# A change to a kernel

A Trainium2 kernel in raw Bass. Each change is traced through the code before it is run; then its result is given, and at the end why.

## The inputs

From the reference program:

~~~python
kernel_name = 'mk_xattn_ffn_d4_seqx_r8_2e6fd9'
~~~

The reference program's inputs, by name, type and shape:

~~~text
x: float32 [16, 128, 128]
ctx_1024: float32 [16, 128, 128]
mask_BxS2_bk0: bool [16, 128]
L0_xattn_wq: float32 [128, 128]
L0_xattn_bq: float32 [128]
L0_xattn_wk: float32 [128, 128]
L0_xattn_bk: float32 [128]
L0_xattn_wv: float32 [128, 128]
L0_xattn_bv: float32 [128]
L0_xattn_wo: float32 [128, 128]
L0_xattn_bo: float32 [128]
L0_ffn_w_r1: float32 [128, 32]
L0_ffn_b_r1: float32 [32]
L0_ffn_w_r2: float32 [32, 8]
L0_ffn_b_r2: float32 [8]
L0_ffn_w_h1: float32 [128, 32]
L0_ffn_b_h1: float32 [32]
L0_ffn_w_h2: float32 [32, 1]
L0_ffn_b_h2: float32 [1]
L0_ffn_expert_w1: float32 [8, 256, 64]
L0_ffn_expert_b1: float32 [8, 64]
L0_ffn_expert_w2: float32 [8, 64, 384]
L0_ffn_expert_b2: float32 [8, 384]
L0_ffn_w_s1: float32 [256, 64]
L0_ffn_b_s1: float32 [64]
L0_ffn_w_s2: float32 [64, 384]
L0_ffn_b_s2: float32 [384]
L0_ffn_shared_weight: float32 []
L0_ffn_w_f1: float32 [128, 256]
L0_ffn_b_f1: float32 [256]
L0_ffn_w_f2: float32 [256, 128]
L0_ffn_b_f2: float32 [128]
L0_ffn_integration_weight: float32 [128]
L0_ffn_mu: float32 [128]
L1_xattn_Wq: float32 [128, 128]
L1_xattn_bq: float32 [128]
L1_xattn_Wk: float32 [128, 128]
L1_xattn_bk: float32 [128]
L1_xattn_Wv: float32 [128, 128]
L1_xattn_bv: float32 [128]
L1_xattn_Wo: float32 [128, 128]
L1_xattn_bo: float32 [128]
L1_xattn_w1: float32 [64, 3]
L1_xattn_b1: float32 [64]
L1_xattn_w2: float32 [64, 64]
L1_xattn_b2: float32 [64]
L1_xattn_w3: float32 [1, 64]
L1_xattn_b3: float32 [1]
L1_ffn_router_w: float32 [128, 14]
L1_ffn_w1: float32 [14, 128, 256]
L1_ffn_b1: float32 [14, 256]
L1_ffn_w2: float32 [14, 256, 128]
L1_ffn_b2: float32 [14, 128]
L2_xattn_Wq1: float32 [128, 128]
L2_xattn_Wk1: float32 [128, 128]
L2_xattn_Wv1: float32 [128, 128]
L2_xattn_Wq2: float32 [128, 128]
L2_xattn_Wk2: float32 [128, 128]
L2_xattn_Wv2: float32 [128, 128]
L2_xattn_fc1_w: float32 [128, 128]
L2_xattn_fc1_b: float32 [128]
L2_xattn_fc2_w: float32 [128, 128]
L2_xattn_fc2_b: float32 [128]
L2_xattn_ln1_g: float32 [128]
L2_xattn_ln1_b: float32 [128]
L2_xattn_ln2_g: float32 [128]
L2_xattn_ln2_b: float32 [128]
L2_xattn_ln3_g: float32 [128]
L2_xattn_ln3_b: float32 [128]
L2_ffn_w_q: float32 [2048, 128]
L2_ffn_keys: float32 [8, 32, 2, 128]
L2_ffn_expert_down: float32 [1024, 128]
L2_ffn_expert_up: float32 [1024, 128]
L2_ffn_norm_w: float32 [128]
L3_xattn_Wq: float32 [128, 128]
L3_xattn_Wk: float32 [128, 128]
L3_xattn_Wv: float32 [128, 128]
L3_xattn_Wo: float32 [128, 128]
L3_xattn_bo: float32 [128]
L3_ffn_weight: float32 [128, 128]
L3_ffn_gate_w: float32 [8, 128]
L3_ffn_lora_U: float32 [8, 16, 128]
L3_ffn_lora_V: float32 [8, 128, 16]
~~~

## The kernel

This version passes the check below. Parts that the changes do not touch are left out, as marked.

~~~python
import concourse.bass as bass
from concourse import mybir
from contextlib import ExitStack, contextmanager
import math
F32 = mybir.dt.float32
BF16 = mybir.dt.bfloat16
U8 = mybir.dt.uint8
U32 = mybir.dt.uint32
ALU = mybir.AluOpType
ACT = mybir.ActivationFunctionType
AX = mybir.AxisListType
B, S, D = 16, 128, 128
NH, HD = 16, 8
P = 128
T = 2
# ... lines 16 to 18 left out
J = 2
ROW_MAX, ROW_MASK = 8, 10
SCORE_SCALE = float(HD) ** -0.5
# ... lines 22 to 25 left out
CH = 512
NCH = B * S // CH
@contextmanager
def cleared_semaphores(nc):
    taken = []
    def new_semaphore(name):
        taken.append(nc.alloc_semaphore(name=name))
# ... lines 33 to 36 left out
class Banks:
    def __init__(self, names, banks, filled, freed):
        self.place = {}
        self.per_pass = [0] * len(banks)
        for n, name in enumerate(names):
            k = n % len(banks)
            self.place[name] = (k, self.per_pass[k])
            self.per_pass[k] += 1
        self.banks, self.filled, self.freed = banks, filled, freed
    def bank(self, name):
        return self.banks[self.place[name][0]]
    def _value(self, name, i):
        k, n = self.place[name]
        return k, i * self.per_pass[k] + n + 1
    def wait_free(self, pe, name, i):
        k, value = self._value(name, i)
        pe.wait_ge(self.freed[k], value)
    def fill(self, ins, name):
        ins.then_inc(self.filled[self.place[name][0]], 1)
    def wait_filled(self, eng, name, i):
        k, value = self._value(name, i)
        eng.wait_ge(self.filled[k], value)
    def free(self, ins, name):
        ins.then_inc(self.freed[self.place[name][0]], 1)
    def wait_freed(self, eng, name, i):
        k, value = self._value(name, i)
        eng.wait_ge(self.freed[k], value + 1)
class Chain:
    def __init__(self, eng, sem, per_pass):
        self.eng, self.sem, self.per_pass = eng, sem, per_pass
# ... lines 67 to 89 left out
    def scale(self, pool, first, last, rms=False, step=1):
# ... lines 91 to 99 left out
class RowNorm:
    ON_ACT = (3, 7, 11)
    def __init__(self, nc, m, new_semaphore, tag, xn, banks, away, rms_gain=None):
# ... lines 103 to 107 left out
        self.xn_made_act = new_semaphore(f"{tag}_xn_made_act")
# ... lines 109 to 125 left out
        self.row_stats.scale(pool, RowStats.KNOWN, B, rms=self.rms_gain is not None).then_inc(self.rstd_made, 1)
# ... lines 127 to 162 left out
    x, xnT, identity = m["x"], m["xnT"], m["identity"]
    with cleared_semaphores(nc) as new_semaphore, ExitStack() as ctx:
        def sem(name):
            return new_semaphore(f"{tag}_{name}")
# ... lines 167 to 199 left out
def cross_attention(nc, m, w, tag, meanwhile, masked_keys=False, causal=False, first=None, keys=None):
    if first is not None:
        first_layernorm(nc, m, tag + "_ln", first)
    x, xnT, ctxT, identity = m["x"], m["xnT"], m["ctxT"], m["identity"]
    kinds = range(2 * T) if keys is None else range(T, 2 * T)
    KINDS, AHEAD = len(kinds), 5 if keys is None else T
    with cleared_semaphores(nc) as new_semaphore, ExitStack() as ctx:
        def sb(name, shape):
            return ctx.enter_context(nc.sbuf_tensor(f"{tag}_{name}", shape, F32))
        def ps(name, shape):
            return ctx.enter_context(nc.psum_tensor(f"{tag}_{name}", shape, F32))
        def sem(name):
            return new_semaphore(f"{tag}_{name}")
# ... lines 213 to 401 left out
        def _(act):
            def store(n):
                i, kind, t = n // KINDS, kinds[n % KINDS], n % T
                batches, source = slice(4 * i, 4 * i + 4), projection_bank(n)[:, :, :]
                act.wait_ge(projected, n + 1)
                if kind >= T:
                    nc.scalar.activation(q_all[:, batches, t, :], source, ACT.Identity, bias=w["bq"][:, t:t + 1]) \
                        .then_inc(stored, 1)
                elif masked_keys:
                    if i >= 2:
                        act.wait_ge(k_expanded, T * J * (i - 1))
                    nc.scalar.activation(k_plain[i % 2][:, t, :, :], source, ACT.Identity, bias=w["bk"][:, t:t + 1]) \
                        .then_inc(stored, 1)
            def exponentials(c, half):
# ... lines 416 to 419 left out
                nc.scalar.activation(probs[c % 2][:, 2 * pair:2 * pair + 2], scores2[:, :, :, :, :], ACT.Exp,
                                     scale=SCORE_SCALE).then_inc(exp_done, 1)
            def store_o(c):
                act.wait_ge(pv_done, c + 1)
                nc.scalar.copy(o[:, :, :], o_ps[c % 2][:, 0:T, :]).then_inc(o_stored, 1)
            def store_flat(c):
                act.wait_ge(o_flipped, c + 1)
                nc.scalar.copy(o_flat[:, :], o_ps[c % 2][:, 0, :]).then_inc(flat_stored, 1)
# ... lines 428 to 448 left out
        def _(dve):
# ... lines 450 to 459 left out
            def store_v(c):
# ... lines 461 to 464 left out
                V.tensor_tensor(v[c % 2][:, :, 0::2, 0:HD], side_ps[:, 1, :].rearrange(heads, j=J, d=HD),
                                w["bv"][:, :].rearrange(heads, j=J, d=HD), ALU.add).then_inc(v_stored, 1)
# ... lines 467 to 496 left out
def tempered_attention(nc, m, w, tag, meanwhile):
    x, xnT, ctxT, identity = m["x"], m["xnT"], m["ctxT"], m["identity"]
    KINDS, AHEAD = 4, 5
    PARTS = ((0, 12), (12, B))
    with cleared_semaphores(nc) as new_semaphore, ExitStack() as ctx:
        def sb(name, shape):
            return ctx.enter_context(nc.sbuf_tensor(f"{tag}_{name}", shape, F32))
        def ps(name, shape):
            return ctx.enter_context(nc.psum_tensor(f"{tag}_{name}", shape, F32))
        def sem(name):
            return new_semaphore(f"{tag}_{name}")
# ... lines 508 to 517 left out
        room = squares[1].rearrange("p g j t s -> p (g j t) s")
# ... lines 519 to 595 left out
        def _(pe):
# ... lines 597 to 723 left out
            def project_v(c):
# ... lines 725 to 728 left out
                mm(side_ps[:, 0, :], ctxT[:, c, :], w["wv"][:, :], start=True, stop=True).then_inc(v_projected, 1)
# ... lines 730 to 794 left out
        def _(act):
            A = nc.scalar.activation
            def store(n):
                i, kind, t = n // KINDS, n % KINDS, n % T
                fours, source = slice(4 * i, 4 * i + 4), projection_bank(n)[:, :, :]
                act.wait_ge(projected, n + 1)
                if kind >= T:
                    A(q_all[:, fours, t, :], source, ACT.Identity, bias=w["bq"][:, t:t + 1]).then_inc(stored, 1)
                else:
                    for j in range(J):
                        ins = A(k_heads[:, fours, t, j, :], source, ACT.Identity,
                                scale=m["parity"][:, j:j + 1], bias=w["bkj"][:, T * j + t:T * j + t + 1])
                    ins.then_inc(stored, 1)
# ... lines 808 to 814 left out
            def store_sums(c):
# ... lines 816 to 818 left out
                nc.scalar.copy(sums[:, :], sums_ps[c % 2][:, 0, :]).then_inc(sums_stored, 1)
# ... lines 820 to 831 left out
            def hidden(part):
                width = NH * (PARTS[part][1] - PARTS[part][0])
                act.wait_ge(multiplied, 4 * part + 2)
                A(h1[:, heads(part)], net_ps[0:64, 256:256 + width], ACT.Gelu, bias=w["b1"][:, 0:1]).then_inc(moved, 1)
                act.wait_ge(multiplied, 4 * part + 3)
                A(h2[:, heads(part)], net_ps[0:64, 64:64 + width], ACT.Gelu, bias=w["b2"][:, 0:1]).then_inc(moved, 1)
# ... lines 838 to 841 left out
            def tempered_exponentials(c, pair):
# ... lines 843 to 845 left out
                A(probs[c % 2][:, 2 * pair:2 * pair + 2], scores[pair][:, :, :, :, :], ACT.Exp).then_inc(tempered_exped, 1)
            def store_flat(c):
# ... lines 848 to 850 left out
                nc.scalar.copy(o_flat[c % 2], o_ps[c % 2][:, 0, :]).then_inc(flat_stored, 1)
# ... lines 852 to 886 left out
        def _(dve):
# ... lines 888 to 904 left out
            def sum_rows(n):
                fours = slice(4 * (n // 2), 4 * (n // 2) + 4)
                if n % 2:
                    norm.wait_stored(dve, n // 2)
                    V.tensor_reduce(x_sums[:, fours], xnT[:, fours, :], AX.X, ALU.add).then_inc(rows_summed, 1)
                else:
                    V.tensor_reduce(ctx_sums[:, fours], ctxT[:, fours, :], AX.X, ALU.add).then_inc(rows_summed, 1)
# ... lines 912 to 942 left out
            def temper_queries(i):
                rows = q_all[:, 4 * i:4 * i + 4, :, :].rearrange("p b t s -> p (b t) s")
                factor = temper[:, 4 * i:4 * i + 4, :].rearrange("p b t -> p (b t)")
                V.tensor_tensor(rows, rows, factor.unsqueeze(2).broadcast_to([P, 4 * T, S]), ALU.mult).then_inc(q_tempered, 1)
            def store_v(c):
# ... lines 948 to 951 left out
                V.tensor_tensor(v[c % 2][:, :, 0::2, 0:HD], side_ps[:, 0, :].rearrange(by_head, j=J, d=HD),
                                w["bv"][:, :].rearrange(by_head, j=J, d=HD), ALU.add).then_inc(v_stored, 1)
# ... lines 954 to 1015 left out
def refine_experts(nc, m, w, tag, meanwhile):
    E, PAIRS, ITERS, DT = 8, 4, 2, 0.1
    ALPHA, BETA, GATE = range(3)
# ... lines 1019 to 1048 left out
    x, xnT, identity = m["x"], m["xnT"], m["identity"]
# ... lines 1050 to 1052 left out
        for n, (it, c) in enumerate(CONTROLS):
            for g, (r, part) in enumerate(PARTS[it]):
                yield n, it, c, g, r, part
    with cleared_semaphores(nc) as new_semaphore, ExitStack() as ctx:
        def sb(name, shape, dt=F32):
            return ctx.enter_context(nc.sbuf_tensor(f"{tag}_{name}", shape, dt))
        def sem(name):
            return new_semaphore(f"{tag}_{name}")
        def ps(name):
            return ctx.enter_context(nc.psum_tensor(f"{tag}_{name}", [P, CH], F32))
        def pair(name, shape, dt=F32):
# ... lines 1064 to 1087 left out
        work = Banks(names, [ps(f"work{k}") for k in range(2)],
                     [sem(f"work_filled{k}") for k in range(2)], [sem(f"work_freed{k}") for k in range(2)])
# ... lines 1090 to 1137 left out
            def mm(out, lhs, rhs, start=True, stop=True):
                return nc.tensor.matmul(out, lhs, rhs, start=start, stop=stop)
# ... lines 1140 to 1243 left out
        def _(act):
            own = Chain(act, act_step, 0)
            A = nc.scalar.activation
# ... lines 1247 to 1288 left out
            A(sw_tanh[:, :], w["shared_weight"][:, :], ACT.Tanh, scale=0.5).then_inc(sw_made, 1)
            for i in range(NCH):
                norm.act(act, i)
            for n, it, c, g, r, part in steps():
# ... lines 1293 to 1310 left out
                if (r, part) == (1, BETA):
# ... lines 1312 to 1314 left out
                    for r_ in BRANCHES:
                        out = gated[BETA][r_][:, :]
                        A(out, out, ACT.Ln, bias=half[:, 0:1], scale=0.5).then_inc(logs_made, 1)
            stages(len(CONTROLS), 0)
        @block.vector
        def _(dve):
# ... lines 1321 to 1461 left out
            def move(n, it, c, r):
                gate = [gated[GATE][k][:, :] for k in range(3)]
                source, used = (gated[ALPHA][r], alpha_used[r]) if it else (gated[BETA][r], beta_used[r])
                ctl.wait_freed(dve, (n, r, GATE), 0)
                STT(gate[r], gate[r], 1.0, source[:, :], ALU.add, ALU.mult).then_inc(used, 1)
# ... lines 1467 to 1480 left out
            for n, it, c, g, r, part in steps():
# ... lines 1482 to 1486 left out
                elif r != SHARED and part == ALPHA:
                    remember(n, c, r)
                elif r != SHARED and part == GATE:
                    move(n, it, c, r)
# ... lines 1491 to 1501 stand in the diff
        def sb(name, shape, dt=F32):
            return ctx.enter_context(nc.sbuf_tensor(f"{tag}_{name}", shape, dt))
        def sem(name):
            return new_semaphore(f"{tag}_{name}")
        def ps(name, shape):
            return ctx.enter_context(nc.psum_tensor(f"{tag}_{name}", shape, F32))
        rows = sb("rows", [P, B, D])
# ... lines 1509 to 1511 left out
        in_row, steps, tiles, ends = sb("in_row", [P, E]), sb("over", [P, E, B]), sb("tiles", [P, E]), sb("ends", [P, E])
        offset, spread, place = sb("offset", [P, E]), sb("spread", [P, E, B]), sb("place", [P, B])
# ... lines 1514 to 1520 stand in the diff
        sorted_dram, y_dram = m["sorted_dram"], m["y_dram"]
        logits_ps, counts_ps = ps("logits_ps", [P, B, E]), ps("counts_ps", [P, 2, E])
        turn_ps = [ps(f"turn_ps{k}", [P, GT, P]) for k in range(2)]
        hidden_ps = [ps(f"hidden_ps{k}", [P, 4, P]) for k in range(2)]
        y_ps = [ps(f"y_ps{k}", [P, D]) for k in range(2)]
        logits_made, below_made, exps_made, in_row_made, counted = [
            sem(n) for n in ("logits_made", "below_made", "exps_made", "in_row_made", "counted")]
        placed, tiles_known, scattered = sem("placed"), sem("tiles_known"), sem("scattered")
# ... lines 1529 to 1533 left out
        dve_step, added = sem("dve_step"), sem("added")
# ... lines 1535 to 1547 stand in the diff
            for g in range(NG):
                sp.wait_ge(y_stored, group(g).stop)
                sp.dma_start(y_dram.rearrange("(j p) d -> p j d", p=P)[:, group(g), :],
                             y_sb[:, group(g), :]).then_inc(y_written, 16)
            sp.wait_ge(y_written, 16 * NG)
        @block.gpsimd
        def _(pool):
            norm.pool(pool)
# ... lines 1556 to 1562 stand in the diff
                if j >= RING:
# ... lines 1564 to 1570 stand in the diff
                                             bass.IndirectOffsetOnAxis(ap=place_u[:, b:b + 1], axis=0)) \
                    .then_inc(gathered[b // 4], 16)
            row_stats.scale_known(pool)
        @block.tensor
        def _(pe):
            mm = nc.tensor.matmul
            for i in range(NCH + 1):
                if i < NCH:
                    norm.pe(pe, i)
                if i:
                    norm.wait_stored(pe, i - 1)
                    for b in range(4 * i - 4, 4 * i):
                        ins = mm(logits_ps[:, b, :], xnT[:, b, :], w["router_w"][:, :], start=True, stop=True)
            ins.then_inc(logits_made, 1)
# ... lines 1585 to 1592 stand in the diff
                    ins = nc.tensor.transpose(turn_ps[g % 2][:, j % GT, :], sorted_sb[:, j, :], identity[:, :])
                ins.then_inc(turned, 1)
            def first_half(j):
                pe.wait_ge(fetched, j + 1)
# ... lines 1597 to 1602 stand in the diff
                ins.then_inc(hidden_made, 1)
            def second_half(j):
# ... lines 1605 to 1613 left out
            for j in range(NT + LAG):
# ... lines 1615 to 1618 left out
                if j >= LAG:
                    second_half(j - LAG)
        @block.scalar
        def _(act):
            A = nc.scalar
            for i in range(NCH):
# ... lines 1625 to 1630 stand in the diff
                    act.wait_ge(y_made, j - 3)
                for f in range(F2):
                    A.activation(hidden[j % 4][:, f, :], hidden_ps[j % 2][:, f, :], ACT.Gelu,
                                 bias=held[j % RING][:, B1 + f:B1 + f + 1]).then_inc(gelu_made, 1)
        @block.vector
        def _(dve):
# ... lines 1637 to 1671 left out
            V.tensor_scalar(tile_u[:, 0:NT], tile_f[:, :], float(E - 1), None, ALU.min).then_inc(tiles_known, 1)
# ... lines 1673 to 1676 left out
            def store_turned(g):
# ... lines 1678 to 1681 left out
                V.tensor_copy(xs[g % 2][:, 0:n, :], turn_ps[g % 2][:, 0:n, :]).then_inc(xs_stored, 1)
            store_turned(0)
            for j in range(NT + LAG):
                if j < NT and j % GT == 1 and j // GT + 1 < NG:
                    store_turned(j // GT + 1)
                if j >= LAG:
                    dve.wait_ge(y_made, j - LAG + 1)
                    V.tensor_tensor(y_sb[:, j - LAG, :], y_ps[(j - LAG) % 2][:, :],
                                    held[(j - LAG) % RING][:, B2:B2 + D], ALU.add).then_inc(y_stored, 1)
# ... lines 1691 to 1697 left out
def gated_lora(nc, m, w, tag, meanwhile):
    E, R = 8, 16
    x, xnT, identity = m["x"], m["xnT"], m["identity"]
    with cleared_semaphores(nc) as new_semaphore, ExitStack() as ctx:
        def sb(name, shape):
            return ctx.enter_context(nc.sbuf_tensor(f"{tag}_{name}", shape, F32))
        def ps(name, shape):
            return ctx.enter_context(nc.psum_tensor(f"{tag}_{name}_ps", shape, F32))
# ... lines 1706 to 1715 left out
        norm = RowNorm(nc, m, new_semaphore, tag, sb("xn", [P, B, D]), [out_ps[0][:, :, :], out_ps[1][:, :, :],
# ... lines 1717 to 1756 left out
        def _(act):
# ... lines 1758 to 1761 left out
            for i in range(NCH):
                act.wait_ge(flipped, i + 1)
                nc.scalar.copy(low_t[i][:, :, :], flip_ps[:, :, :]).then_inc(flip_stored, 1)
        @block.vector
        def _(dve):
# ... lines 1767 to 1782 left out
            for i in range(NCH):
                dve.wait_ge(projected, i + 1)
                V.tensor_tensor(low[i].rearrange("p q e r -> p (q e) r"),
                                low_ps[i].rearrange("p q (e r) -> p (q e) r", r=R),
                                gate[:, 4 * i:4 * i + 4, :].rearrange("p q e -> p (q e)").unsqueeze(2)
# ... lines 1788 to 1794 stand in the diff
    ATTEND = ("project", "values", "scores", "length", "mask", "top", "exp", "flip", "pv", "stats", "scale", "turn")
    STAGES = [(name, a) for a in range(2) for name in ATTEND]
    STAGES += [("widen", 2), ("narrow", 2), ("stats", 2), ("scale", 2), ("add", 2)]
    ORDER = [(name, a, c) for _, c, name, a in
             sorted((n + SKEW * c, c, name, a) for n, (name, a) in enumerate(STAGES) for c in range(NCH))]
    with cleared_semaphores(nc) as new_semaphore, ExitStack() as ctx:
        def sb(name, shape, dt=F32):
            return ctx.enter_context(nc.sbuf_tensor(f"{tag}_{name}_sb", shape, dt))
        def sem(name):
            return new_semaphore(f"{tag}_{name}")
        def ps(name):
# ... lines 1806 to 1815 stand in the diff
        sums, inv = chunk("sums", [P, 4]), chunk("inv", [P, 4])
        stats, mean_var = chunk("stats", [P, 4, 6]), chunk("mean_var", [P, 4, 2])
        var_eps, rstd = chunk("var_eps", [P, 4]), chunk("rstd", [P, 4])
        neg_mean, shift = chunk("neg_mean", [P, 4]), chunk("shift", [P, 4])
# ... lines 1820 to 1826 stand in the diff
        counts = Banks([(a, c) for name, a, c in ORDER if name == "scores"], [ps("counts")],
                       [sem("counts_filled")], [sem("counts_freed")])
# ... lines 1829 to 1834 left out
        norm = RowNorm(nc, m, new_semaphore, tag, rows, [scores.banks[c][:, :, :] for c in range(NCH)],
# ... lines 1836 to 1840 left out
        def tokens(t, c):
            return t[:, 4 * c:4 * c + 4, :]
# ... lines 1843 to 1871 left out
        def _(pe):
            mm = nc.tensor.matmul
            def product(use, a, c, terms):
                work.wait_free(pe, (use, a, c), 0)
                bank = work.bank((use, a, c))
                for where, lhs, rhs in terms:
                    ins = mm(bank[where], lhs, rhs, start=True, stop=True)
                work.fill(ins, (use, a, c))
            def transposed(use, a, c, source):
                work.wait_free(pe, (use, a, c), 0)
                for q in range(4):
                    ins = nc.tensor.transpose(work.bank((use, a, c))[:, q, :], source[:, q, :], identity[:, :])
                work.fill(ins, (use, a, c))
            ALL = (slice(None), slice(None), slice(None))
            def quarter(q):
                return slice(None), q, slice(None)
# ... lines 1888 to 1894 stand in the diff
                    else:
                        for i in {0: (0, 1), 1: (2,), 2: (3,), 3: ()}[c]:
# ... lines 1897 to 1917 stand in the diff
                    mm(counts.bank((a, c))[0:4, 1, 0:1], nonzero[c][:, :], m["ones_sq"][:, 0:1],
                       start=True, stop=True).then_inc(length_made[c], 1)
                elif name == "mask":
# ... lines 1921 to 1924 left out
                    scores.fill(ins, (a, c))
                elif name == "flip":
                    scores.wait_freed(pe, (a, c), 0)
# ... lines 1928 to 1935 stand in the diff
                elif name == "widen":
                    work.wait_freed(pe, ("turned", 1, c), 0)
                    product("hid", a, c, [(ALL, w["fc1_w"][:, :], sT[c][:, :, :])])
                elif name == "narrow":
                    work.wait_freed(pe, ("hid", a, c), 0)
                    product("fc", a, c, [(quarter(q), hid[c][:, q, :], w["fc2_w"][:, :]) for q in range(4)])
            counts.wait_freed(pe, (1, NCH - 1), 0)
# ... lines 1943 to 1948 left out
        def _(act):
            A = nc.scalar
            def store(use, a, c, out):
                work.wait_filled(act, (use, a, c), 0)
                work.free(A.copy(out[:, :, :], work.bank((use, a, c))[:, :, :]), (use, a, c))
            for name, a, c in ORDER:
                if name == "project":
# ... lines 1956 to 1964 stand in the diff
                        ins = A.activation(probs[c][:, q, :], scores.bank((a, c))[:, q, :], ACT.Exp,
                                           bias=neg_max[c][:, q:q + 1], scale=SCORE_SCALE, accum_out=sums[c][:, q:q + 1])
                    scores.free(ins, (a, c))
                elif name == "flip":
                    store("flip", a, c, probsT[c])
                elif name == "scale":
                    act.wait_ge(rstd_made[c], a + 1)
                    for q in range(4):
                        ins = A.activation(z[c][:, q, :], z[c][:, q, :], ACT.Identity, scale=rstd[c][:, q:q + 1],
                                           bias=shift[c][:, q:q + 1])
                    ins.then_inc(normed[c], 1)
                elif name == "turn":
                    use = ("turned", a, c)
                    work.wait_filled(act, use, 0)
                    work.free(A.activation(sT[c][:, :, :], work.bank(use)[:, :, :], ACT.Identity,
                                           scale=w[f"ln{a + 1}_gain"][:, 0:1], bias=w[f"ln{a + 1}_shift"][:, 0:1]), use)
# ... lines 1981 to 1987 left out
        def _(dve):
            V = nc.vector
            own = Chain(dve, dve_step, 0)
            def count(a, c):
                counts.wait_filled(dve, (a, c), 0)
                V.tensor_scalar(nonzero[c][:, :], counts.bank((a, c))[:, 0, 0:4], 0.0, None, ALU.not_equal) \
                    .then_inc(nonzero_made[c], 1)
            def measure_length(a, c):
                dve.wait_ge(length_made[c], a + 1)
                counts.free(V.tensor_copy(length[c][:, :], counts.bank((a, c))[0:4, 1, 0:1]), (a, c))
                counts.wait_freed(dve, (a, c), 0)
# ... lines 1999 to 2042 left out
            for name, a, c in ORDER:
# ... lines 2044 to 2051 left out
                elif name == "narrow":
                    narrow(a, c)
                elif name == "stats":
# ... lines 2055 to 2061 stand in the diff
    x, xnT, identity = m["x"], m["xnT"], m["identity"]
    with cleared_semaphores(nc) as new_semaphore, ExitStack() as ctx:
        def sb(name, shape):
            return ctx.enter_context(nc.sbuf_tensor(f"{tag}_{name}_sb", shape, F32))
        def sem(name):
            return new_semaphore(f"{tag}_{name}")
        def ps(name, shape):
            return ctx.enter_context(nc.psum_tensor(f"{tag}_{name}", shape, F32))
        spare, taken = m["spare"], [m["fold"].shape[1]]
# ... lines 2071 to 2098 left out
                       [work_ps[i][:, :, :] for i in (2, 3)], sb("away", [P, B]), rms_gain=w["norm_w"])
        def chunks(i):
# ... lines 2101 to 2116 stand in the diff
                uses += [("finish", out_group(i - 1), 0)]
        place = {use: n for n, use in enumerate(uses)}
        block = ctx.enter_context(nc.Block())
        def bank(use):
            return work_ps[place[use] % WORK]
        def wait_free(eng, use):
            n = place[use]
            if n >= WORK:
                eng.wait_ge(work_freed[n % WORK], n // WORK)
        def fill(ins, use):
            ins.then_inc(work_filled[place[use] % WORK], 1)
        def wait_filled(eng, use):
            eng.wait_ge(work_filled[place[use] % WORK], place[use] // WORK + 1)
        def free(ins, use):
            ins.then_inc(work_freed[place[use] % WORK], 1)
        def wait_freed(eng, use):
            eng.wait_ge(work_freed[place[use] % WORK], place[use] // WORK + 1)
# ... lines 2134 to 2139 left out
        def _(pe):
# ... lines 2141 to 2147 left out
            def hide(g, c):
# ... lines 2149 to 2152 left out
                tokens = xnT[:, GB * g:GB * g + GB, :].rearrange("p q (u j s) -> p j (q u) s", u=4, j=4)
                for k in range(4):
                    for j in range(4):
# ... lines 2156 to 2166 stand in the diff
                if b:
                    pe.wait_ge(weighted, b)
# ... lines 2169 to 2173 left out
            def project_out(g):
# ... lines 2175 to 2177 left out
                for k in range(K):
                    for j in range(4):
                        rows = slice(K * j, K * j + K)
# ... lines 2181 to 2198 left out
            for c in range(KK):
                hide(0, c)
# ... lines 2201 to 2208 stand in the diff
                    give(i - 1)
                if out_group(i) is not None:
                    project_out(out_group(i))
                if i and out_group(i - 1) is not None:
                    finish(out_group(i - 1))
        @block.scalar
        def _(act):
            A = nc.scalar
            def gelu(g, c):
# ... lines 2218 to 2220 left out
                free(A.activation(act_out, bank(use)[:, :, :], ACT.Gelu), use)
            def store_half(b):
                act.wait_ge(sim_made, b + 1)
# ... lines 2224 to 2236 stand in the diff
                    act.wait_ge(given_made, b)
                else:
                    act.wait_ge(zeroed, 2)
                for u in range(4):
                    rows = slice(K * u, K * u + K)
                    A.copy(blocks[rows, :, u, :], right_t[rows, :, :]).then_inc(blocks_made, 1)
# ... lines 2243 to 2253 left out
            for i in ROUNDS:
                if exists(i + 1):
                    store_half(i + 1)
                if i and out_group(i - 1) is not None:
                    store_out(out_group(i - 1))
                if i == 0:
                    for c in range(KK):
# ... lines 2261 to 2268 stand in the diff
        def _(pool):
            TT = nc.gpsimd.tensor_tensor
# ... lines 2271 to 2277 left out
            for b in range(B):
# ... lines 2279 to 2295 left out
                for n, side in enumerate((1, 0)):
                    hot = factors[:, side, :, 2 * K * side:2 * K * side + K]
                    second = factors[:, side, :, 2 * K * side + K:2 * K * side + 2 * K]
                    TT(second, second, hot, ALU.subtract).then_inc(split_made, 1)
# ... lines 2300 to 2386 left out
def _layout(a):
# ... lines 2388 to 2410 left out
    for tag, wq, wk, wv, wo, bq, bk, bv, bo in (
        ("l0", a["L0_xattn_wq"], a["L0_xattn_wk"], a["L0_xattn_wv"], a["L0_xattn_wo"],
         a["L0_xattn_bq"], a["L0_xattn_bk"], a["L0_xattn_bv"], a["L0_xattn_bo"]),
        ("l1", a["L1_xattn_Wq"].T, a["L1_xattn_Wk"].T, a["L1_xattn_Wv"].T, a["L1_xattn_Wo"].T,
         a["L1_xattn_bq"], a["L1_xattn_bk"], a["L1_xattn_bv"], a["L1_xattn_bo"]),
        ("l3", a["L3_xattn_Wq"].T, a["L3_xattn_Wk"].T, a["L3_xattn_Wv"].T, a["L3_xattn_Wo"].T,
# ... lines 2417 to 2431 left out
    parity = (p[:, None] // 16 % J == np.arange(J)[None]).astype(f)
# ... lines 2433 to 2447 left out
GROUPS = ("l0", "l0f", "l1", "l1f", "l2", "l2f", "l2u", "l3", "l3f")
# ... lines 2449 to 2536 left out
def build(nc, dram, where, out):
    with ExitStack() as ctx:
# ... lines 2539 to 2549 left out
        for n, d in dram.items():
            loaded[n] = ctx.enter_context(nc.semaphore(n + "_loaded"))
            if n not in GROUPS + ("common", "first"):
                m[n] = group[n]
        by_group = {g: {} for g in GROUPS}
        for name, (g, first, shape) in where.items():
# ... lines 2556 to 2572 left out
        m["xnT"] = ctx.enter_context(nc.sbuf_tensor("xnT", [P, B, S], F32))
        for name, per_batch in (("row_stats", [6]), ("row_mean_var", [2]), ("row_var_eps", []), ("row_rstd", [])):
            m[name] = ctx.enter_context(nc.sbuf_tensor(name, [P, B] + per_batch, F32))
        stored = ctx.enter_context(nc.semaphore("stored"))
        slots_filled = ctx.enter_context(nc.semaphore("slots_filled"))
# ... lines 2578 to 2580 left out
        def fill_slots(sp):
            sp.dma_start(m["sorted_dram"].rearrange("(j p) d -> p j d", p=P),
                         m["identity"][:, :].unsqueeze(1).broadcast_to([P, slots // P, D])).then_inc(slots_filled, 16)
# ... lines 2584 to 2598 left out
        def rest(sp):
            wait(sp, *others)
            load(sp, "l0f", "l1", "l2", "l3f")
        run = [
            ("l0_xattn", cross_attention, "l0", dict(masked_keys=True, first=rest), lambda sp: wait(sp, "l0f")),
            ("l0_ffn", refine_experts, "l0f", {}, lambda sp: (load(sp, "l3"), wait(sp, "l1", "l2", "l3"))),
# ... lines 2605 to 2620 stand in the diff
            def _(sp):
                sp.dma_start(out, m["x"][:, :, :]).then_inc(stored, 16)
# ... lines 2623 to 2635 left out
~~~

## The check

Each version is built for the chip and then run in the instruction-level simulator with its race detector on. The run must end, and the outputs must be finite and agree with the reference within bounds. A version can fail by a data race, a semaphore race, a deadlock, NaN or inf, wrong values, a read of memory that it has not written, or a refusal by the build. The simulator fills memory that was never written with NaN and refuses most reads of bytes that still belong to an earlier tile. The race detector takes semaphore waits and drains, with what follows from them, as order. Queue order serves between TensorE's matmuls and transposes, except in the row-tile case below; on another engine it does not order a compute instruction's write after an earlier compute instruction's read, whatever the distance. It also counts as data races, when nothing orders them, two engines on one PSUM bank and 32-partition quadrant, reads included; two matmuls from different row tiles of one tiling mode into one bank and quadrant; and two Pool instructions in which different Q7 cores both read or both write the same 16 partitions, the cores being counted from each operand's start partition. A wait on an engine's compute instruction covers its earlier compute instructions. Most reads of SBUF or PSUM bytes last written under another tensor's name are refused, padding included.

## Change 1, to the kernel above

~~~diff
--- before.py
+++ after.py
@@ -1491,11 +1491,11 @@
                 if r == 1 and part == GATE and not it or r == 0 and part == GATE and it:
                     late(n, 6 if it else 5)
             stages(len(CONTROLS), 0)
-def top1_experts(nc, m, w, tag, meanwhile):
+def top1_experts(nc, m, w, tag, meanwhile, keys_ahead, values_ahead, last_keys, ahead_of):
     E, F2, GT = 14, 2, 4
     NT = B * S // P + E - 1
     NG = -(-NT // GT)
-    LAG, RING = 2, 5
+    LAG, RING, EARLY = 2, 5, 7
     W1, W2, B1, B2 = 0, F2 * P, 2 * F2 * P, 2 * F2 * P + F2
     x, xnT, identity = m["x"], m["xnT"], m["identity"]
     with cleared_semaphores(nc) as new_semaphore, ExitStack() as ctx:
@@ -1514,7 +1514,8 @@
         place_u = sb("place_u", [P, B], U32)
         past, tile_f, tile_u = sb("past", [P, NT, E]), sb("tile_f", [P, NT]), sb("tile_u", [P, 32], U32)
         total, weight = sb("total", [P, B]), sb("weight", [P, B])
-        sorted_sb, y_sb = sb("sorted", [P, NT, D]), sb("y", [P, NT, D])
+        sorted_sb = sb("sorted", [P, NT, D])
+        y_sb = sorted_sb
         xs = [sb(f"xs{k}", [P, GT, P]) for k in range(2)]
         held = [sb(f"held{k}", [P, B2 + D]) for k in range(RING)]
         hidden = [sb(f"hidden{k}", [P, F2, P]) for k in range(4)]
@@ -1535,13 +1536,19 @@
         row_stats = RowStats(nc, m, new_semaphore, tag)
         norm = RowNorm(nc, m, new_semaphore, tag, rows, [turn_ps[0][:, :, :], turn_ps[1][:, :, :]] +
                        [hidden_ps[0][:, :, :], hidden_ps[1][:, :, :]], sb("away", [P, B]))
+        ahead_made, ahead_stored, scattered_early = sem("ahead_made"), sem("ahead_stored"), sem("scattered_early")
+        second, last = ahead_of
+        ahead = [("keys", i, 0) for i in range(NCH)] + [("values", i, 0) for i in range(NCH)]
+        ahead += [("last", i, t) for i in range(NCH) for t in range(T)]
+        ahead_banks = [hidden_ps[0], hidden_ps[1], turn_ps[1]]
         block = ctx.enter_context(nc.Block())
         def group(g):
             return slice(GT * g, min(GT * g + GT, NT))
         @block.sync
         def _(sp):
             meanwhile(sp)
-            sp.wait_ge(scattered, 16 * B)
+            sp.wait_ge(scattered_early, 16 * EARLY)
+            sp.wait_ge(scattered, 16 * (B - EARLY))
             for g in range(NG):
                 sp.dma_start(sorted_sb[:, group(g), :],
                              sorted_dram.rearrange("(j p) d -> p j d", p=P)[:, group(g), :]).then_inc(loaded[g], 16)
@@ -1556,7 +1563,7 @@
             pool.wait_ge(placed, 1)
             for b in range(B):
                 nc.gpsimd.indirect_dma_start(sorted_dram[:, :], bass.IndirectOffsetOnAxis(ap=place_u[:, b:b + 1], axis=0),
-                                             rows[:, b, :], None).then_inc(scattered, 16)
+                                             rows[:, b, :], None).then_inc(scattered_early if b < EARLY else scattered, 16)
             pool.wait_ge(tiles_known, 1)
             for j in range(NT):
                 e = pool.value_load(tile_u[0:1, j:j + 1], min_val=0, max_val=E - 1)
@@ -1564,7 +1571,8 @@
                     pool.wait_ge(y_stored, j - RING + 1)
                 nc.gpsimd.tensor_copy(held[j % RING][:, :], w["experts"][:, bass.ds(e, 1), :].rearrange("p a f -> p (a f)")) \
                     .then_inc(fetched, 1)
-            pool.wait_ge(scattered, 16 * B)
+            pool.wait_ge(scattered_early, 16 * EARLY)
+            pool.wait_ge(scattered, 16 * (B - EARLY))
             pool.wait_ge(y_written, 16 * NG)
             for b in range(B):
                 nc.gpsimd.indirect_dma_start(rows[:, b, :], None, y_dram[:, :],
@@ -1585,8 +1593,24 @@
             pe.wait_ge(in_row_made, 1)
             mm(counts_ps[:, 1, :], m["ones_sq"][:, :], in_row[:, :], start=True, stop=True)
             mm(counts_ps[:, 0, :], w["before"][:, :], in_row[:, :], start=True, stop=True).then_inc(counted, 1)
+            for n, (kind, i, t) in enumerate(ahead):
+                if n >= 3:
+                    pe.wait_ge(ahead_stored, n - 2)
+                if n == 2 * NCH:
+                    pe.wait_ge(scattered_early, 16 * EARLY)
+                bank, batches = ahead_banks[n % 3], slice(4 * i, 4 * i + 4)
+                if kind == "keys":
+                    ins = mm(bank[:, :, :], second["Wk2"][:, :], m["ctxT"][:, batches, :], start=True, stop=True)
+                elif kind == "values":
+                    for q in range(4):
+                        ins = mm(bank[:, q, :], m["ctxT"][:, 4 * i + q, :], second["Wv2"][:, :], start=True, stop=True)
+                else:
+                    ins = mm(bank[:, :, :], last["wk"][:, t, :], m["ctxT"][:, batches, :], start=True, stop=True)
+                ins.then_inc(ahead_made, 1)
             def turn(g):
                 pe.wait_ge(loaded[g], 16)
+                if g == 1:
+                    pe.wait_ge(ahead_stored, len(ahead))
                 if g >= 2:
                     pe.wait_ge(xs_stored, g - 1)
                 for j in range(group(g).start, group(g).stop):
@@ -1597,6 +1621,8 @@
                 pe.wait_ge(xs_stored, j // GT + 1)
                 if j >= 2:
                     pe.wait_ge(gelu_made, F2 * (j - 1))
+                else:
+                    pe.wait_ge(ahead_stored, len(ahead))
                 for f in range(F2):
                     ins = mm(hidden_ps[j % 2][:, f, :], held[j % RING][:, W1 + P * f:W1 + P * f + P],
                              xs[j // GT % 2][:, j % GT, :], start=True, stop=True)
@@ -1625,6 +1651,16 @@
                 norm.act(act, i)
             act.wait_ge(below_made, 1)
             A.activation(exps[:, :, :], below[:, :, :], ACT.Exp).then_inc(exps_made, 1)
+            for n, (kind, i, t) in enumerate(ahead):
+                act.wait_ge(ahead_made, n + 1)
+                bank, batches = ahead_banks[n % 3], slice(4 * i, 4 * i + 4)
+                if kind == "last":
+                    for j in range(J):
+                        ins = A.activation(last_keys[:, batches, t, j, :], bank[:, :, :], ACT.Identity,
+                                           scale=m["parity"][:, j:j + 1], bias=last["bk"][:, T * j + t:T * j + t + 1])
+                else:
+                    ins = A.copy((keys_ahead if kind == "keys" else values_ahead)[:, batches, :], bank[:, :, :])
+                ins.then_inc(ahead_stored, 1)
             for j in range(NT):
                 act.wait_ge(hidden_made, j + 1)
                 if j >= 4:
@@ -1788,7 +1824,7 @@
                                 .broadcast_to([P, 4 * E, R]), ALU.mult).then_inc(low_made, 1)
             for i in range(NCH):
                 add(i)
-def two_attentions(nc, m, w, tag, meanwhile, fold_of):
+def two_attentions(nc, m, w, tag, meanwhile, fold_of, keys_ahead, values_ahead):
     x, xnT, ctxT, identity = m["x"], m["xnT"], m["ctxT"], m["identity"]
     Q4 = [P, 4, S]
     SKEW = 1
@@ -1806,10 +1842,16 @@
             return ctx.enter_context(nc.psum_tensor(f"{tag}_{name}", Q4, F32))
         def chunk(name, shape=Q4, dt=F32):
             return [sb(f"{name}{c}", shape, dt) for c in range(NCH)]
+        def room(n):
+            spare = m["spare"][:, m["fold"].shape[1]:]
+            return [spare[:, (NCH * n + c) * 4 * S:(NCH * n + c + 1) * 4 * S].rearrange("p (q s) -> p q s", q=4)
+                    for c in range(NCH)]
         rows = sb("rows", [P, B, D])
         qT, kT, v, z, sT = chunk("qT"), chunk("kT"), chunk("v"), chunk("z"), chunk("sT")
         probs, probsT, hid = qT, kT, qT
-        res = [[rows[:, 4 * c:4 * c + 4, :] for c in range(NCH)], chunk("res1"), chunk("res2")]
+        keys = [kT, [keys_ahead[:, 4 * c:4 * c + 4, :] for c in range(NCH)]]
+        values = [v, [values_ahead[:, 4 * c:4 * c + 4, :] for c in range(NCH)]]
+        res = [[rows[:, 4 * c:4 * c + 4, :] for c in range(NCH)], room(0), room(1)]
         nonzero, length = chunk("nonzero", [P, 4]), chunk("length", [4, 1])
         neg = chunk("neg", [4, S], BF16)
         raw_max, neg_max = chunk("raw_max", [P, 4]), chunk("neg_max", [P, 4])
@@ -1820,7 +1862,8 @@
         last_b = sb("last_b", [P, D])
         uses = {"project": ("q", "k"), "values": ("v",), "flip": ("flip",), "pv": ("pv",),
                 "turn": ("turned",), "widen": ("hid",), "narrow": ("fc",)}
-        work = Banks([(use, a, c) for name, a, c in ORDER for use in uses.get(name, ())], [ps(f"work{k}") for k in range(3)],
+        made_ahead = [("k", 1), ("v", 1)]
+        work = Banks([(use, a, c) for name, a, c in ORDER for use in uses.get(name, ()) if (use, a) not in made_ahead], [ps(f"work{k}") for k in range(3)],
                      [sem(f"work_filled{k}") for k in range(3)], [sem(f"work_freed{k}") for k in range(3)])
         scores = Banks([(a, c) for name, a, c in ORDER if name == "scores"], [ps(f"scores{k}") for k in range(4)],
                        [sem(f"scores_filled{k}") for k in range(4)], [sem(f"scores_freed{k}") for k in range(4)])
@@ -1888,7 +1931,7 @@
             for freed in work.freed + scores.freed + counts.freed:
                 pe.sem_inc(freed, 1)
             for name, a, c in ORDER:
-                source = tokens(ctxT if a else xnT, c)
+                source = tokens(xnT, c)
                 if name == "project":
                     if a:
                         work.wait_freed(pe, ("turned", 0, c), 0)
@@ -1897,21 +1940,24 @@
                             norm.pe(pe, i)
                         norm.wait_stored(pe, c)
                     product("q", a, c, [(ALL, w[f"Wq{a + 1}"][:, :], sT[c][:, :, :] if a else source)])
-                    product("k", a, c, [(ALL, w[f"Wk{a + 1}"][:, :], source)])
+                    if not a:
+                        product("k", a, c, [(ALL, w["Wk1"][:, :], source)])
                 elif name == "values":
-                    product("v", a, c, [(quarter(q), source[:, q, :], w[f"Wv{a + 1}"][:, :]) for q in range(4)])
+                    if not a:
+                        product("v", a, c, [(quarter(q), source[:, q, :], w["Wv1"][:, :]) for q in range(4)])
                 elif name == "scores":
                     work.wait_freed(pe, ("q", a, c), 0)
-                    work.wait_freed(pe, ("k", a, c), 0)
+                    if not a:
+                        work.wait_freed(pe, ("k", a, c), 0)
                     scores.wait_free(pe, (a, c), 0)
                     bank = scores.bank((a, c))
                     for q in range(4):
-                        mm(bank[:, q, :], qT[c][:, q, :], kT[c][:, q, :], start=(q == 0), stop=False)
+                        mm(bank[:, q, :], qT[c][:, q, :], keys[a][c][:, q, :], start=(q == 0), stop=False)
                     if a == 0:
                         mm(bank[:, :, :], m["ident_bf"][:, :], m["future_bf"][:, :, :], start=False, stop=False)
                     counts.wait_free(pe, (a, c), 0)
                     for q in range(4):
-                        ins = mm(counts.bank((a, c))[:, 0, q:q + 1], kT[c][:, q, :], qT[c][:, q, 0:1], start=True, stop=True)
+                        ins = mm(counts.bank((a, c))[:, 0, q:q + 1], keys[a][c][:, q, :], qT[c][:, q, 0:1], start=True, stop=True)
                     counts.fill(ins, (a, c))
                 elif name == "length":
                     pe.wait_ge(nonzero_made[c], a + 1)
@@ -1928,8 +1974,9 @@
                     transposed("flip", a, c, probs[c])
                 elif name == "pv":
                     work.wait_freed(pe, ("flip", a, c), 0)
-                    work.wait_freed(pe, ("v", a, c), 0)
-                    product("pv", a, c, [(quarter(q), probsT[c][:, q, :], v[c][:, q, :]) for q in range(4)])
+                    if not a:
+                        work.wait_freed(pe, ("v", a, c), 0)
+                    product("pv", a, c, [(quarter(q), probsT[c][:, q, :], values[a][c][:, q, :]) for q in range(4)])
                 elif name == "turn":
                     pe.wait_ge(normed[c], a + 1)
                     transposed("turned", a, c, z[c])
@@ -1956,9 +2003,11 @@
                     if a == 0:
                         norm.act(act, c)
                     store("q", a, c, qT[c])
-                    store("k", a, c, kT[c])
+                    if not a:
+                        store("k", a, c, kT[c])
                 elif name == "values":
-                    store("v", a, c, v[c])
+                    if not a:
+                        store("v", a, c, v[c])
                 elif name == "exp":
                     act.wait_ge(neg_max_made[c], a + 1)
                     for q in range(4):
@@ -2055,7 +2104,7 @@
                     statistics(a, c)
                 elif name == "add":
                     add(a, c)
-def product_keys(nc, m, w, tag, meanwhile, keys, keys_of):
+def product_keys(nc, m, w, tag, meanwhile):
     H, K, GB, TERMS = 8, 32, 4, 4
     KK, WORK = K // GB, 4
     FAR = 1.0e30
@@ -2101,16 +2150,12 @@
             if i < 2 or (i - 2) // GB + 1 >= NCH:
                 return []
             return [((i - 2) // GB + 1, 2 * ((i - 2) % GB) + c) for c in range(2)]
-        def key_product(i):
-            return i // 2 if i % 2 and i // 2 < T * NCH else None
         def out_group(i):
             return (i - GB - 1) // GB if i > GB and (i - GB - 1) % GB == 0 and (i - GB - 1) // GB < NCH else None
         ROUNDS = range(B + 4)
         uses = [("hid", 0, c) for c in range(KK)]
         for i in ROUNDS:
             uses += [("hid", g, c) for g, c in chunks(i)]
-            if key_product(i) is not None:
-                uses += [("key", key_product(i), 0)]
             if out_group(i) is not None:
                 uses += [("out", out_group(i), j) for j in range(4)]
             if i and out_group(i - 1) is not None:
@@ -2156,11 +2201,6 @@
                         ins = mm(bank(use)[K * j:K * j + K, k, :], w["down"][:, 4 * c + k, :], tokens[:, j],
                                  start=True, stop=True)
                 fill(ins, use)
-            def make_keys(n):
-                use = ("key", n, 0)
-                wait_free(pe, use)
-                fill(mm(bank(use)[:, :, :], keys_of["wk"][:, n % T, :], m["ctxT"][:, 4 * (n // T):4 * (n // T) + 4, :],
-                        start=True, stop=True), use)
             def give(b):
                 pe.wait_ge(left_turned, b + 1)
                 pe.wait_ge(blocks_made, 4 * b + 4)
@@ -2201,8 +2241,6 @@
             for i in ROUNDS:
                 for g, c in chunks(i):
                     hide(g, c)
-                if key_product(i) is not None:
-                    make_keys(key_product(i))
                 if exists(i + 2):
                     score(i + 2)
                 if exists(i - 1):
@@ -2224,13 +2262,6 @@
                 if b >= 2:
                     act.wait_ge(sums_made, 2 * b - 2)
                 A.copy(second_sim[b % 2][:, :, :], sim_ps[b % 2][:, :, 1, :]).then_inc(half_stored, 1)
-            def store_keys(n):
-                use, t = ("key", n, 0), n % T
-                wait_filled(act, use)
-                for j in range(J):
-                    ins = A.activation(keys[:, 4 * (n // T):4 * (n // T) + 4, t, j, :], bank(use)[:, :, :], ACT.Identity,
-                                       scale=m["parity"][:, j:j + 1], bias=keys_of["bk"][:, T * j + t:T * j + t + 1])
-                free(ins, use)
             def spread(b):
                 act.wait_ge(right_turned, b + 1)
                 if b:
@@ -2261,8 +2292,6 @@
                         gelu(0, c)
                 for g, c in chunks(i):
                     gelu(g, c)
-                if key_product(i) is not None:
-                    store_keys(key_product(i))
                 if exists(i):
                     spread(i)
         @block.gpsimd
@@ -2605,16 +2634,24 @@
             ("l1_xattn", tempered_attention, "l1", {}, lambda sp: (load(sp, "l1f", "l2f"), wait(sp, "l1f"), fill_slots(sp))),
             ("l1_ffn", top1_experts, "l1f", {}, lambda sp: wait(sp, "l2f")),
             ("l2_xattn", two_attentions, "l2", dict(fold_of=by_group["l2f"]), lambda sp: (load(sp, "l2u"), wait(sp, "l2u"))),
-            ("l2_ffn", product_keys, "l2f", dict(), lambda sp: None),
+            ("l2_ffn", product_keys, "l2f", {}, lambda sp: None),
             ("l3_xattn", cross_attention, "l3", dict(causal=True), lambda sp: wait(sp, "l3f")),
             ("l3_ffn", gated_lora, "l3f", {}, lambda sp: None),
         ]
+        ahead = dict(ahead_of=(by_group["l2"], by_group["l3"]))
         for name, layer, tag, options, meanwhile in run:
+            if name == "l1_ffn":
+                ahead["last_keys"] = ctx.enter_context(nc.sbuf_tensor("last_keys", [P, B, T, J, S], F32))
+                brief = ctx.enter_context(ExitStack())
+                ahead["keys_ahead"], ahead["values_ahead"] = [
+                    brief.enter_context(nc.sbuf_tensor(n, [P, B, S], F32)) for n in ("keys_ahead", "values_ahead")]
+                options = ahead
+            if name == "l2_xattn":
+                options["keys_ahead"], options["values_ahead"] = ahead["keys_ahead"], ahead["values_ahead"]
+            if name == "l3_xattn":
+                options["keys"] = ahead["last_keys"]
             if name == "l2_ffn":
-                options["keys"] = ctx.enter_context(nc.sbuf_tensor("last_keys", [P, B, T, J, S], F32))
-                options["keys_of"] = by_group["l3"]
-            if name == "l3_xattn":
-                options["keys"] = run[-3][3]["keys"]
+                brief.close()
             layer(nc, m, by_group[tag], tag, meanwhile, **options)
         with nc.Block() as block:
             @block.sync
~~~

### Trace

1. Hunks in order.
- `top1_experts` signature: four new parameters; `EARLY = 7`.
- `y_sb = sorted_sb`: the separate [P, 29, 128] tensor goes, since NT = 16 + 13 = 29.
- Semaphores `ahead_made`, `ahead_stored`, `scattered_early`; a list `ahead` of 4 + 4 + 8 = 16 products; banks `hidden_ps[0]`, `hidden_ps[1]`, `turn_ps[1]`.
- Scatter increments split 7 and 9, with both SP and Pool waits split.
- PE: the product loop, a wait in `turn(1)`, and one in `first_half` for j < 2. ACT: the matching evacuations.
- `two_attentions`: `room` puts `res1` and `res2` in `m["spare"]`; `keys`/`values` lists; `made_ahead` removes 8 uses from `work`; PE and ACT guards.
- `product_keys`: key products, uses and stores removed.
- `build`: `last_keys`, `keys_ahead`, `values_ahead` allocated before `l1_ffn`; `brief.close()` before `l2_ffn`.

2. Alias of y and sorted. Can DVE write `y_sb[:, j, :]` before PE has transposed `sorted_sb[:, j, :]`? The write sits behind `dve.wait_ge(y_made, j - LAG + 1)`. For tile 0, y_made 1 comes from a second half that consumes the first half, which waits `xs_stored, 1`, which follows turn 0. A middle tile, 13, is in group 3; its first half waits `xs_stored, 4`, so turn(3) is complete. Tile 28 is in group 7 and waits `xs_stored, 8`. Loads: turn(g) waits `loaded[g], 16`, and each load touches only its own group, so the DVE write follows the load through PE. The output DMA waits `y_stored, group(g).stop`, which for g = 0 is 4 and for g = 7 is 29. All tiles have been rewritten as y before they are read as y. No overlap remains.

3. Split scatter. `scattered_early` gets 7 × 16 = 112 and `scattered` gets 9 × 16 = 144. SP waits 112 and 16 * (16 - 7) = 144; Pool waits the same before gathering into `rows`. Each wait is for the full count of its semaphore, so no partial DMA count can satisfy it, which is the danger the Trainium skill's DMA page describes for DMAs sharing a semaphore. Another waiter on `scattered` at 256 is not printed; DVE lines 1637 to 1671 are left out.

4. PE ring of three banks. n = 0, 1, 2 go to hidden 0, hidden 1, turn 1 with no wait. Are these free? RowNorm used all four of turn and hidden. The logits loop runs `norm.wait_stored(pe, i - 1)` for i = 1..4, so all four chunks were evacuated before `logits_made`. Then n = 3 waits `ahead_stored, 1`, which is bank 0's evacuation; n = 8 waits 6, which is item 5, same bank 2; n = 15 waits 13, item 12, same bank 0. ACT reads item n after `ahead_made, n + 1`. PE writing another bank meanwhile is legal: the PSUM page forbids only the same bank and quadrant.

5. Leaving the ring. `turn(0)` uses `turn_ps[0]`, outside the ring. `turn(1)` waits `ahead_stored, 16`. first_half(0) and first_half(1) use hidden 0 and 1 and take the new else branch to 16; from j = 2 `gelu_made` on ACT stands later in ACT order. Each bank's last read, items 15, 13 and 14, is covered.

6. Could PE stop at n = 8? It waits for 112 on `scattered_early`. Pool scatters after `placed`, and nothing in ACT's new loop feeds `placed` on the printed lines; `exps_made` and `counted` both precede the new loops on their engines. ACT waits at `ahead_made, 9` only. Pool's scatters come before `tiles_known` and `fetched`, so no later PE step is needed. No cycle shows.

7. Operands of the products. Keys: lhsT `Wk2`, moving `ctxT` [P, 4, 128] is 512 columns, one bank. Values: four 128-column matmuls, each start=True on disjoint columns with no accumulation, so cleared bits lose nothing. Last: `wk[:, t, :]` with `bk[:, T * j + t]` and `parity`, the same expressions as the removed `make_keys` and `store_keys`. ACT reads PSUM and writes fp32 SBUF, which is legal. Two activations write j = 0 and 1; only the second increments, and it covers the first. List order (i, t) covers all 4 × 2 slices.

8. Are the weights there? `rest` loads `l2`; the l0_ffn entry loads `l3` and waits `l1`, `l2`, `l3`. Both finish before `l1_ffn`. `ctxT` was read in `l1_xattn` earlier than this, and by the former l2 and l3 products later than this, so its content is already there.

9. Arguments. For `l1_ffn`, `options = ahead` holds `ahead_of`, `last_keys`, `keys_ahead`, `values_ahead`: exactly the four parameters. `l2_xattn` gets two more beside `fold_of`. `l2_ffn` gets none, and its `keys` and `keys_of` parameters are gone. `l3_xattn` gets `keys` under the same tensor name that was written, so no foreign-name read occurs. `last_keys` is allocated before `brief`, so closing `brief` releases the newest two first.

10. `two_attentions`, a = 1. `work` no longer contains ("k", 1, c) or ("v", 1, c). Printed uses of them: `product` in project and values, three `wait_freed`, two `store`. All are under `if not a`. The remaining sequence is filled and freed in ORDER by every engine, so a bank's fill n waits for its predecessor in that bank, whose consumer stands earlier in ORDER. Bank rotation shifts but counts come from `place`.

11. Did the removed k store order anything? kT[c] is also `probsT`. At a = 1 the flip store writes kT[c] after `work.wait_filled("flip", 1, c)`, which PE fills after its a = 0 pv matmuls read it. qT[c] at a = 1 is written after PE filled ("q", 1, c), later than the a = 0 flip transposes. The exp that overwrites qT waits `neg_max_made`; the a = 1 counts matmul reads qT after the scores, and mask and length depend on counts, as before. `source` for a = 1 is unused now, so xnT there is harmless. Softmax and pv read `values[a][c]`, settled by the previous block.

12. Spare. `room(0)` spans columns 0 to 2048 beyond fold and `room(1)` 2048 to 4096: 16 KiB, disjoint from fold and from each other. Each chunk is 4 * S = 512 columns, reshaped to q = 4, s = 128. The size of `m["spare"]`, and whether the `l2u` DMA lands there, are in left-out lines. `product_keys` takes from the same offset while using l2's ffn weights, which fits a region free of them; its own later use starts in another block, after res is dead.

13. Space. `l1_ffn` grows by 32 + 16 KiB less 14.5 KiB; `l2_xattn` by 48 less 16 KiB. The resident group buffers are not printed, so the total cannot be formed.

14. `product_keys` without keys. Hid, out and finish remain in `uses`; both engines drop the key at the same place. At round 5 the four out uses fill all banks; hide in round 6 needs them freed by `store_out` in ACT's round 6, which stands before `gelu`. `store_half(7)` before it needs `score(7)`, issued in PE's round 5 ahead of `project_out`. That order holds.

15. Weighing. No fault is established. The riskiest new access is PE's reuse of `hidden_ps` and `turn_ps[1]` around the products, closed by `norm.wait_stored` on entry and `pe.wait_ge(ahead_stored, len(ahead))` on exit. Residual doubt rests on the size and neighbours of `spare` and on SBUF space. The forecast is a pass; a build refusal for space would be the next candidate.

Verdict before the run: it passes the check (chance of passing: 80 in 100).

### Result

The version passed the check. It also gave the right result on a Trainium2 chip.

## Why change 1 passed

A near version failed with a semaphore race:

~~~text
SemaphoreRace: PE (I-7760) waits for semaphore $123 l1f_scattered >= 112, which can be met by Pool (I-7029) (incremented it to 16), Pool (I-7032) (incremented it to 32), Pool (I-7035) (incremented it to 48), Pool (I-7038) (incremented it to 64), Pool (I-7041) (incremented it to 80), Pool (I-7044) (incremented it to 96), Pool (I-7047) (incremented it to 112) and also by Pool (I-7056) (incremented it to 160), Pool (I-7059) (incremented it to 176), Pool (I-7062) (incremented it to 192), Pool (I-7065) (incremented it to 208), Pool (I-7068) (incremented it to 224), Pool (I-7071) (incremented it to 240), Pool (I-7074) (incremented it to 256): on hardware the wait may pass after either.
~~~

From that version to this one:

~~~diff
--- before.py
+++ after.py
@@ -1496,5 +1496,5 @@
     NT = B * S // P + E - 1
     NG = -(-NT // GT)
-    LAG, RING = 2, 5
+    LAG, RING, EARLY = 2, 5, 7
     W1, W2, B1, B2 = 0, F2 * P, 2 * F2 * P, 2 * F2 * P + F2
     x, xnT, identity = m["x"], m["xnT"], m["identity"]
@@ -1537,5 +1537,5 @@
         norm = RowNorm(nc, m, new_semaphore, tag, rows, [turn_ps[0][:, :, :], turn_ps[1][:, :, :]] +
                        [hidden_ps[0][:, :, :], hidden_ps[1][:, :, :]], sb("away", [P, B]))
-        ahead_made, ahead_stored = sem("ahead_made"), sem("ahead_stored")
+        ahead_made, ahead_stored, scattered_early = sem("ahead_made"), sem("ahead_stored"), sem("scattered_early")
         second, last = ahead_of
         ahead = [("keys", i, 0) for i in range(NCH)] + [("values", i, 0) for i in range(NCH)]
@@ -1548,5 +1548,6 @@
         def _(sp):
             meanwhile(sp)
-            sp.wait_ge(scattered, 16 * B)
+            sp.wait_ge(scattered_early, 16 * EARLY)
+            sp.wait_ge(scattered, 16 * (B - EARLY))
             for g in range(NG):
                 sp.dma_start(sorted_sb[:, group(g), :],
@@ -1563,5 +1564,5 @@
             for b in range(B):
                 nc.gpsimd.indirect_dma_start(sorted_dram[:, :], bass.IndirectOffsetOnAxis(ap=place_u[:, b:b + 1], axis=0),
-                                             rows[:, b, :], None).then_inc(scattered, 16)
+                                             rows[:, b, :], None).then_inc(scattered_early if b < EARLY else scattered, 16)
             pool.wait_ge(tiles_known, 1)
             for j in range(NT):
@@ -1571,5 +1572,6 @@
                 nc.gpsimd.tensor_copy(held[j % RING][:, :], w["experts"][:, bass.ds(e, 1), :].rearrange("p a f -> p (a f)")) \
                     .then_inc(fetched, 1)
-            pool.wait_ge(scattered, 16 * B)
+            pool.wait_ge(scattered_early, 16 * EARLY)
+            pool.wait_ge(scattered, 16 * (B - EARLY))
             pool.wait_ge(y_written, 16 * NG)
             for b in range(B):
@@ -1596,5 +1598,5 @@
                     pe.wait_ge(ahead_stored, n - 2)
                 if n == 2 * NCH:
-                    pe.wait_ge(scattered, 16 * 7)
+                    pe.wait_ge(scattered_early, 16 * EARLY)
                 bank, batches = ahead_banks[n % 3], slice(4 * i, 4 * i + 4)
                 if kind == "keys":
~~~

The likeliest break is PE's partial wait on the scatters, in front of the "last" products. Sixteen indirect DMAs each add 16. In the near version all went to `scattered`, which reaches 256, while PE used `pe.wait_ge(scattered, 16 * 7)`. The message says that 112 can be met by I-7029 to I-7047 and also by I-7056 and later Pool DMAs. The value 112 therefore did not name the first seven DMAs.

Here `.then_inc(scattered_early if b < EARLY else scattered, 16)` gives the first seven their own semaphore. Its total is 7 × 16 = 112, exactly what PE waits for. The other nine make 144. SP and Pool wait for both totals, so all 16 scatters still precede the loads of `sorted_sb` and the gathers.

The deciding rule is the message's: a wait must not be satisfiable by an increment that it does not count and that is ordered neither after the wait nor after the increments it counts. The Trainium skill's DMA page gives the hardware ground: a DMA's engines finish independently, and DMAs in flight on one semaphore can fill each other's count.

The added products are also ordered: `norm.wait_stored` before the borrowed banks, `pe.wait_ge(ahead_stored, n - 2)` within the ring, and `pe.wait_ge(ahead_stored, len(ahead))` before `turn(1)` and the first two hidden products. The y alias holds because each DVE write follows, through `y_made` and `xs_stored`, the transposes of its group.

The trace in hindsight. The forecast was right. Step 3 decided it: full counts of 112 and 144, one semaphore for each set of DMAs. Steps 4, 5 and 6 closed the borrowed banks and the possible stall.

Step 10 is false in a count: "three `wait_freed`". The removed uses have two, for ("k", a, c) in scores and ("v", a, c) in pv; both are under `if not a`, so its conclusion stands. Step 11 is false where it says that softmax reads `values[a][c]`: only the pv product reads it, and the scores and counts products read `keys[a][c]`; both lists are written in the previous block at a = 1, so that conclusion stands too.

Steps 12 and 13 rested on left-out lines, the size of `m["spare"]` and the SBUF total. The result settles that the build accepts the space and that the simulator finds no conflict there. Step 3's doubt about another waiter on `scattered` at 256 is settled too: the semaphore now totals 144, so such a wait would never be met, and the run ended. Step 15 ranked the banks above the split semaphore, although the near version failed at the latter.

To carry over. When a change adds a wait for only some of the DMAs that increment one semaphore, check whether later DMAs, ordered neither after the wait nor after the increments it counts, can also supply that count; if they can, either order them so, or give the early ones a semaphore whose full total is the waited value and make every wait for all of them cover both semaphores.
